# A change to a kernel

A Trainium2 kernel in raw Bass. Each change is traced through the code before it is run; then its result is given, and at the end why.

## The kernel

This version passes the check below. Parts that the changes do not touch are left out, as marked.

~~~python
# ... lines 1 to 4 stand in the diff
F32 = mybir.dt.float32
I32 = mybir.dt.int32
ALU = mybir.AluOpType
ACT = mybir.ActivationFunctionType
AX_X = mybir.AxisListType.X
P = 128
NODES, DIM = 12500, 128
EDGES = 200000
MUL, RBF, HID = 32, 8, 64
CUTOFF = 6.0
EPS = 1e-5
TILES = 6
GROUP = TILES * P
SLOTS = 4
QUAD = SLOTS * GROUP
ITERS = EDGES // QUAD
assert EDGES - ITERS * QUAD <= GROUP
SEGS = 16
SEG = QUAD // SEGS
# ... lines 24 to 26 left out
GROUPS = (ITERS + 1) * SLOTS
OFFSET = [u * GROUP for u in range(SLOTS)]
PAIRS = TILES // 2
META = 5 * TILES
HALVES = 2
NEAR = P // HALVES
# ... lines 33 to 38 stand in the diff
REST = NBLK - STEPS * NB
# ... lines 40 to 45 stand in the diff
SPAN = 4 * CUTOFF
TINY = 2e-5 / SPAN
# ... lines 48 to 53 stand in the diff
def gnn_kernel(nc, x, src, dst, sh, dist, node_vec, sc_ws, sc_wv, lin1_ws, lin1_wv,
               fc_w1, fc_w2, fc_w3, lin2_ws, lin2_wv, alpha_w, out):
    lin_table = nc.dram_tensor("lin_table", [NODES, DIM], F32, kind="Internal").ap()
    near_table = nc.dram_tensor("near_table", [GROUPS * P], F32, kind="Internal").ap()
    key_table = nc.dram_tensor("key_table", [GROUPS * GROUP], F32, kind="Internal").ap()
    def node_rows(table, step):
        return table[bass.ds(step * (NB * P), NB * P), :].rearrange("(b p) d -> p b d", p=P)
    def rest_rows(table, j):
        lo = (STEPS * NB + j) * P
# ... lines 63 to 66 left out
    def padded(b):
        return (b * P + group_blocks()[b][1]) * GROUP > EDGES
    def window_steps(b):
# ... lines 70 to 79 stand in the diff
        agg = sb("agg", [P, (NBLK + 1) * COLS])
        skip = sb("skip", [P, NBLK * DIM])
        ident = sb("ident", [P, P])
        iota1 = sb("iota1", [P, P])
# ... lines 84 to 99 left out
        near_at = sb("near_at", [P, 1])
        win_at = sb("win_at", [P, 1])
        at_lo = sb("at_lo", [P, GROUPS])
        at_hi = sb("at_hi", [P, GROUPS])
# ... lines 104 to 110 stand in the diff
            def sem(name):
                return st.enter_context(nc.semaphore(name))
            XB, HB, OB = 6, 3, 3
            xq = s1("xq", [P, XB, NB, DIM])
# ... lines 115 to 168 left out
            CLEAR_POOL = AGG * 3 // 4
            PIECES = 16
# ... lines 171 to 173 left out
            with nc.Block() as block:
                @block.sync
                def _(sp):
# ... lines 177 to 189 left out
                    def weights():
# ... lines 191 to 200 left out
                        for m in range(3):
# ... lines 202 to 204 left out
                            lo = (1 + MUL, 0, MUL)[m]
# ... lines 206 to 218 left out
                    sp.dma_start(w_lin1[0:MUL, 0:MUL], lin1_ws).then_inc(w_lin1_in, 16)
                    for m in range(3):
                        lo = (m + 1) * MUL
                        sp.dma_start(w_lin1[MUL + m:DIM:3, lo:lo + MUL], lin1_wv).then_inc(w_lin1_in, 16)
                    load_x(3)
                    load_x(4)
# ... lines 225 to 232 stand in the diff
                    sp.wait_ge(weights_zeroed, 6)
                    for n in range(STEPS + 1):
                        if n + 2 + XB <= STEPS:
                            sp.wait_ge(h_ready, n + 3)
# ... lines 237 to 243 stand in the diff
                def _(pool):
                    def normalize(n):
                        pool.wait_ge(mean_ready, n + 1)
                        at_least(pool, transposed, n - 1)
# ... lines 248 to 461 left out
        with ExitStack() as st:
            def s2(name, shape, dt=F32):
                return sb(name, shape, dt, st)
            sems = []
            def sem(name):
# ... lines 467 to 476 stand in the diff
            back = s2("back", [P, 1])
            near_lo = s2("near_lo", [P, GB, HALVES])
            near_node_i = s2("near_node_i", [P, GB, NEAR * HALVES], I32)
            near_key = s2("near_key", [P, GB, NEAR * HALVES])
            near_sums = s2("near_sums", [P, 2, MSG + 1])
            far_hot = s2("far_hot", [P, SLOTS, P])
# ... lines 483 to 493 left out
            lin_sh = s2("lin_sh", [P, TILES, 3, MUL])
            dot = s2("dot", [P, TILES, MUL])
            lin_sh0 = s2("lin_sh0", [P, 2, TILES, DIM])
            w_s = s2("w_s", [P, TILES, MUL])
# ... lines 498 to 505 left out
            ps_meta = st.enter_context(nc.psum_tensor("ps_meta", [P, 512], F32))
            ps_k, ps_quot = ps_meta[:, SLOTS * META:SLOTS * META + SEG], ps_meta[:, 512 - SEG:]
            assert SLOTS * META + 2 * SEG <= 512
# ... lines 509 to 519 stand in the diff
            h1_done, h1_ready, h2_done, h2_ready = sem("h1_done"), sem("h1_ready"), sem("h2_done"), sem("h2_ready")
            w_ready, w_read, msg_ready, sums_ready = sem("w_ready"), sem("w_read"), sem("msg_ready"), sem("sums_ready")
            onehot_ready, lin_sh_ready, dot_ready = sem("onehot_ready"), sem("lin_sh_ready"), sem("dot_ready")
            lin_sh0_ready, w_s_ready, o00_ready, o10_ready = (
# ... lines 524 to 530 stand in the diff
                sem("x_landed"), sem("centered"), sem("rows_turned"), sem("hT_ready"), sem("sc_done"), sem("sc_scaled"), sem("skip_ready"))
            def w_part(i):
# ... lines 533 to 540 stand in the diff
                return ps_slot(u)[:, 4 * TILES:]
# ... lines 542 to 553 stand in the diff
            def skip_block(i, b):
                return STEPS * NB + b if isinstance(i, int) else i * NB + (b - NB)
            KEY_STEPS = HALVES
# ... lines 557 to 562 left out
            def spread_m(ap):
                return ap.unsqueeze(2).to_broadcast([P, TILES, 3, MUL])
            with nc.Fori(0, passes):
# ... lines 566 to 591 stand in the diff
                            sp.dma_start(near_table[b * P * P:(b * P + n) * P].rearrange("(g e) -> g e", e=P), near_key[0:n, b, :]).then_inc(near_out, 16)
                            sp.wait_ge(key_step, KEY_STEPS * (b + 1))
                            sp.dma_start(key_table[b * P * GROUP:(b * P + n) * GROUP].rearrange("(g e) -> g e", e=GROUP),
                                         key_all[0:n, b % 2, :]).then_inc(key_out[b], 16)
# ... lines 596 to 662 stand in the diff
                        def layer1(i, k):
                            i, k = i + k // UNITS, k % UNITS
# ... lines 665 to 668 left out
                            rows = slice(k * 4 * RBF, (k + 1) * 4 * RBF)
# ... lines 670 to 733 left out
                        def body(i, share=False, last=False):
                            for u in range(SLOTS):
                                if share and u == 1:
                                    turn_rows(i)
                                layer3(i, u + 1)
                                near_layer(i, u)
                                if u > 0:
                                    node_layer(i, u - 1)
                                elif not isinstance(i, int) or i > 0:
                                    node_layer(i - 1, SLOTS - 1)
                                if not last or u + 3 <= SLOTS:
                                    layer1(i, u + 3)
                                if not last or u + 2 <= SLOTS:
                                    layer2(i, u + 2)
                                segment_sum(i, u)
                                if share and u == 1:
                                    skip_layer(i)
# ... lines 751 to 756 left out
                        node_layer(ITERS - 1, SLOTS - 1)
                        near_layer(ITERS, 0)
                        segment_sum(ITERS, 0)
# ... lines 760 to 769 stand in the diff
                            act.wait_ge(sine_ready, i + 1)
                            act.activation(frac[:, 1, :], frac[:, 1, :], ACT.Square).then_inc(square_ready, 1)
                        def silu1(i, k):
# ... lines 773 to 775 left out
                            act.activation(h1[:, k % 2, :], ps_h1[:, 0:UNIT], ACT.Silu,
                                           scale=float(RBF ** -0.5)).then_inc(h1_ready, 1)
                        def silu2(i, k):
                            i, k = i + k // UNITS, k % UNITS
                            act.wait_ge(h2_done, i * UNITS + k + 1)
# ... lines 781 to 794 stand in the diff
                            act.wait_ge(near_ready, n + 1)
                            at_least(act, l2_ready, n - 1)
                            act.activation(near_sums[:, u % 2, :], ps_near[:, 0:MSG + 1], ACT.Copy).then_inc(near_copied, 1)
                        def copy_sums(i, u):
                            act.wait_ge(sums_ready, i * SLOTS + u + 1)
                            act.activation(sumT[:, u % 2, :], ps_sumT, ACT.Copy).then_inc(sumT_ready, 1)
# ... lines 801 to 805 left out
                        def copy_rows(i):
                            act.wait_ge(rows_turned, i + 1)
                            blk, rows = skip_rows(i)[-1]
                            act.activation(hT_in[:, 0:blk * P + rows], ps_skip[:, 0:blk * P + rows], ACT.Copy).then_inc(hT_ready, 1)
                        def scale_sc(i):
                            act.wait_ge(sc_done, i + 1)
                            for b, rows in skip_rows(i):
# ... lines 813 to 834 stand in the diff
                                if share and u == 2:
                                    scale_sc(i)
                                if not last or u + 3 <= SLOTS:
                                    silu1(i, u + 3)
                                if not last or u + 2 <= SLOTS:
                                    silu2(i, u + 2)
                                if share and u == 0:
# ... lines 842 to 854 stand in the diff
                    def _(dve):
                        def advance():
                            dve.tensor_scalar(near_at[:], near_at[:], float(NEAR), None, ALU.add).then_inc(state_step, 1)
# ... lines 858 to 881 left out
                        def keys(b):
                            n = group_blocks()[b][1]
                            part = near_key[0:n, b, :]
# ... lines 885 to 888 left out
                            dve.scalar_tensor_tensor(out=part, in0=near_node[0:n, b, :], scalar=win_lo[0:n, b:b + 1], in1=part,
                                                     op0=ALU.is_ge, op1=ALU.mult).then_inc(near_step, 1)
                            if b >= 2:
                                dve.wait_ge(key_out[b - 2], 16)
                            for half in range(HALVES):
                                cols = slice(half * HALF_GROUP, (half + 1) * HALF_GROUP)
# ... lines 895 to 906 stand in the diff
                        keys(0)
                        def fractions(i):
                            dve.wait_ge(far_step, 2 * i + 1)
                            dve.tensor_scalar(far[:], far[:], TINY, FAR, ALU.max, ALU.min).then_inc(far_step, 1)
                            dve.wait_ge(far_step, 2 * i + 2)
                            dve.tensor_scalar(ps_k, far[:], per_turn[:, 0:1], ROUND, ALU.mult, ALU.add).then_inc(k_ready, 1)
# ... lines 913 to 919 left out
                            dve.scalar_tensor_tensor(out=frac[:, 0, :], in0=far[:], scalar=per_turn[:, 0:1], in1=ps_k,
                                                     op0=ALU.mult, op1=ALU.subtract).then_inc(frac_ready, 1)
                        def basis(i):
                            dve.wait_ge(square_ready, i + 1)
                            dve.wait_ge(quot_ready, i + 1)
                            dve.scalar_tensor_tensor(out=ps_quot, in0=frac[:, 1, :], scalar=-1.0, in1=ps_quot,
                                                     op0=ALU.add, op1=ALU.mult).then_inc(cut_ready, 1)
# ... lines 927 to 947 stand in the diff
                                far = dve.memset(far_hot[NEAR:, u, :], 0.0)
                            far.then_inc(far_ready, 1)
                            at_least(dve, near_ready, n - 1)
                            dve.wait_ge(meta_ready, n + 1)
                            dve.tensor_tensor(onehot[:, u % 2, h], iota1[:, 0:NEAR].unsqueeze(1).to_broadcast([P, TILES, NEAR])[:, h],
# ... lines 953 to 959 stand in the diff
                            scaled = lin_sh0[:, u % 2]
                            dve.wait_ge(w_ready, n + 1)
                            dve.wait_ge(lin_sh0_ready, n + 1)
# ... lines 963 to 969 stand in the diff
                            if sooner:
                                accumulate(*sooner)
                            dve.wait_ge(w_s_ready, n + 1)
                            dve.tensor_tensor(o01[:, h], spread_m(w_s[:])[:, h], sh_vec(u)[:, h], ALU.mult).then_inc(msg_ready, 1)
                        def skip_sum(i):
                            dve.wait_ge(sc_scaled, i + 1)
                            if isinstance(i, int):
                                for b, rows in skip_rows(i):
                                    lo = skip_block(i, b) * DIM
                                    last = dve.tensor_tensor(skip[0:rows, lo:lo + DIM], rows_in[0:rows, b, :], x_in[0:rows, b, :], ALU.add)
                            else:
                                last = dve.tensor_tensor(skip[:, bass.ds(skip_block(i, 0) * DIM, NB * DIM)], rows_in[:].rearrange("p b d -> p (b d)"),
                                                         x_in[:].rearrange("p b d -> p (b d)"), ALU.add)
                            last.then_inc(skip_ready, 1)
                        def accumulate(i, u):
# ... lines 985 to 989 left out
                            for k, (part, added) in enumerate(((at_lo, lo_added), (at_hi, agg_ready))):
                                rows = agg[:, bass.ds(blk * COLS + k * COLS, COLS)]
# ... lines 992 to 1033 stand in the diff
                nc.sync.sem_clear(range(sems[0].num, sems[0].num + len(sems)))
                nc.all_engine_barrier()
        with ExitStack() as st:
            def s3(name, shape, dt=F32):
                return sb(name, shape, dt, st)
            def sem(name):
                return st.enter_context(nc.semaphore(name))
            BY_ACT = 3
            count = s3("count", [P, NBLK])
            inv = s3("inv", [P, NBLK])
            scale = s3("scale", [P, NBLK])
# ... lines 1045 to 1061 left out
            with nc.Block() as block:
# ... lines 1063 to 1072 left out
                def _(dve):
# ... lines 1074 to 1083 left out
                    for n in range(STEPS + 1):
                        for j in range(BY_ACT if n < STEPS else 0, blocks(n)):
                            blk, rows = n * NB + j, slice(0, P if n < STEPS else REST_ROWS[j])
                            for part in range(2):
                                last = dve.scalar_tensor_tensor(out=in_parts(result[rows, blk, :])[part], in0=by_parts(whole[rows, blk, 1:COUNT])[part],
# ... lines 1089 to 1130 left out
~~~

## The check

Each version is built for the chip and then run in the instruction-level simulator with its race detector on. The run must end, and the outputs must be finite and agree with the reference within bounds. A version can fail by a data race, a semaphore race, a deadlock, NaN or inf, wrong values, a read of memory that it has not written, or a refusal by the build. The simulator fills memory that was never written with NaN and refuses most reads of bytes that still belong to an earlier tile.

## Change 1, to the kernel above

~~~diff
--- before.py
+++ after.py
@@ -1,4 +1,5 @@
 from contextlib import ExitStack
+from dataclasses import dataclass
 import numpy as np
 import concourse.bass as bass
 from concourse import mybir
@@ -33,6 +34,10 @@
 HALF_GROUP = GROUP // HALVES
 assert HALF_GROUP == UNIT == PAIRS * P
 NO_NODE = 1 << 20
+RING = 3
+BURSTS = (52, 48, 28)
+BATCH = 26
+assert sum(BURSTS) == P
 NBLK = -(-NODES // P)
 NB = 4
 STEPS = NBLK // NB
@@ -40,6 +45,7 @@
 REST_ROWS = [min(P, NODES - (STEPS * NB + j) * P) for j in range(REST)]
 MSG = 8 * MUL
 assert REST == 2 and NB == 4
+assert STEPS % RING == 0 and (ITERS - 2 - STEPS) % RING == 0
 ALPHA, COUNT, COLS = 0, DIM + 1, DIM + 2
 LAST_ROWS = 112
 assert PAIRS * LAST_ROWS >= EDGES - ITERS * QUAD and EDGES - ITERS * QUAD <= HALF_GROUP
@@ -48,6 +54,21 @@
 FAR = 65536.0 / SPAN
 ROUND = 1.5 * 2 ** 23
 TURN = float(np.nextafter(np.float32(2 * np.pi), np.float32(0)))
+@dataclass(frozen=True)
+class Turn:
+    i: object
+    phase: int
+    full: object
+    def ahead(self, k):
+        steps = self.phase + k
+        return Turn(self.i + k, steps % RING, self.full + steps // RING)
+    def by_rows(self):
+        return self.phase == 0 and not (isinstance(self.i, int) and self.i == 0)
+def turn_of(i):
+    return Turn(i, i % RING, i // RING)
+def turn_in(t, first, k):
+    start = turn_of(first)
+    return Turn(RING * t + first, start.phase, t + start.full).ahead(k)
 def at_least(eng, sem, value):
     if not isinstance(value, int) or value > 0:
         eng.wait_ge(sem, value)
@@ -70,10 +91,12 @@
         return sum(8 if padded(k) else 7 for k in range(b))
     def blocks(n):
         return NB if n < STEPS else REST
-    def by_unit(ap):
-        return ap.rearrange("p (h j) -> p h j", h=HALVES)
-    def edges(i, u):
-        return bass.ds(i * QUAD + OFFSET[u], GROUP)
+    def edges(i):
+        return bass.ds(i * QUAD, QUAD)
+    def src_rows(i):
+        return src[edges(i)].rearrange("(u h p j) -> p (u h) j", u=SLOTS, h=HALVES, j=PAIRS)
+    def by_halves(ap):
+        return ap.rearrange("p u (h j) -> p (u h) j", h=HALVES)
     with ExitStack() as top:
         def sb(name, shape, dt=F32, ctx=top):
             return ctx.enter_context(nc.sbuf_tensor(name, shape, dt))
@@ -104,7 +127,7 @@
         blk_f = sb("blk_f", [1, GROUPS])
         blk_i = sb("blk_i", [1, GROUPS], I32)
         passes_i = sb("passes_i", [1, 1], I32)
-        src_ix = sb("src_ix", [P, SLOTS, TILES], I32)
+        src_ix = sb("src_ix", [P, RING, SLOTS, TILES], I32)
         with ExitStack() as st:
             def s1(name, shape, dt=F32):
                 return sb(name, shape, dt, st)
@@ -225,8 +248,7 @@
                     load_x(5)
                     for b, n in group_blocks():
                         sp.dma_start(dst_i[0:n, b, :], dst[b * P * GROUP:(b * P + n) * GROUP].rearrange("(g e) -> g e", e=GROUP)).then_inc(dst_in[b], 16)
-                    for u in range(SLOTS):
-                        sp.dma_start(by_unit(src_ix[:, u, :]), src[edges(0, u)].rearrange("(h p j) -> p h j", h=HALVES, j=PAIRS)).then_inc(first_src, 16)
+                    sp.dma_start(by_halves(src_ix[:, 0]), src_rows(0)).then_inc(first_src, 16)
                     for n in range(2):
                         sp.wait_ge(h_ready, n + 1)
                         load_x(n + XB)
@@ -237,7 +259,7 @@
                             load_x(n + 2 + XB)
                         load_weights(n)
                         store(n)
-                    sp.wait_ge(first_src, 16 * SLOTS)
+                    sp.wait_ge(first_src, 16)
                     for b in range(OB):
                         sp.wait_ge(lin_stored[b], 16 * (len(range(b, STEPS, OB)) + (REST if b == STEPS % OB else 0)))
                 @block.gpsimd
@@ -467,10 +489,12 @@
                 sems.append(st.enter_context(nc.semaphore(name)))
                 return sems[-1]
             key_all = s2("key_all", [P, 2, GROUP])
-            meta = s2("meta", [P, SLOTS, META])
-            near_at_node = s2("near_at_node", [P, SLOTS])
-            lin_g = s2("lin_g", [P, SLOTS, TILES, DIM])
-            dist_in = s2("dist_in", [P, SEG])
+            harm = s2("harm", [P, RING, SLOTS, 4 * TILES])
+            key_of = s2("key_of", [P, RING, SLOTS, TILES])
+            near_at_node = s2("near_at_node", [P, RING, SLOTS])
+            lin_g = s2("lin_g", [P, SLOTS * TILES + 1, DIM])
+            row_ix = s2("row_ix", [1, P], I32)
+            dist_in = s2("dist_in", [P, RING, SEG])
             far = s2("far", [P, SEG])
             turn_half = s2("turn_half", [P, SEG])
             wrap = s2("wrap", [P, 1])
@@ -509,11 +533,15 @@
             ps_l2 = ps_sums[:, MSG:MSG + COLS]
             key_step = sem("key_step")
             key_out = [sem(f"key_out{b}") for b in range(GB)]
-            src_in = [sem(f"src_in{u}") for u in range(SLOTS)]
-            key_in = [sem(f"key_in{u}") for u in range(SLOTS)]
-            harm_in = [sem(f"harm_in{u}") for u in range(SLOTS)]
+            src_in = [sem(f"src_in{c}") for c in range(RING)]
+            key_in = [sem(f"key_in{c}") for c in range(RING)]
+            harm_in = [sem(f"harm_in{c}") for c in range(RING)]
+            near_in = [sem(f"near_in{c}") for c in range(RING)]
+            dist_landed = [sem(f"dist_landed{c}") for c in range(RING)]
+            row_ix_in = sem("row_ix_in")
+            row_landed = [sem(f"row_landed{k}") for k in range(len(BURSTS))]
             gathered = [sem(f"gathered{u}") for u in range(SLOTS)]
-            dist_landed, far_step, blk_ready = sem("dist_landed"), sem("far_step"), sem("blk_ready")
+            far_step, blk_ready = sem("far_step"), sem("blk_ready")
             far_set = sem("far_set")
             square_ready, cut_ready, half_ready = sem("square_ready"), sem("cut_ready"), sem("half_ready")
             k_ready, frac_ready, sine_ready, rbf_ready = sem("k_ready"), sem("frac_ready"), sem("sine_ready"), sem("rbf_ready")
@@ -524,7 +552,6 @@
                 sem("lin_sh0_ready"), sem("w_s_ready"), sem("o00_ready"), sem("o10_ready"))
             lo_added, agg_ready, meta_ready = sem("lo_added"), sem("agg_ready"), sem("meta_ready")
             near_ready, near_copied, sumT_ready, l2_ready = sem("near_ready"), sem("near_copied"), sem("sumT_ready"), sem("l2_ready")
-            near_in = [sem(f"near_in{u}") for u in range(SLOTS)]
             recip_done, quot_ready = sem("recip_done"), sem("quot_ready")
             state_step, near_step, near_out, far_ready, harm_ready = sem("state_step"), sem("near_step"), sem("near_out"), sem("far_ready"), sem("harm_ready")
             x_landed, centered, rows_turned, hT_ready, sc_done, sc_scaled, skip_ready = (
@@ -533,8 +560,22 @@
                 return ps_w[:, 0:TILES * P].rearrange("p (t w c) -> p t w c", t=TILES, c=MUL)[:, :, i, :]
             def held(i):
                 return slice(0, TILES, HALVES) if isinstance(i, int) and i == ITERS else slice(0, TILES)
-            def landed(i):
-                return 16 * (TILES * ITERS + PAIRS) if isinstance(i, int) and i == ITERS else 16 * TILES * (i + 1)
+            def landed(s, u):
+                if isinstance(s.i, int) and s.i == ITERS:
+                    return 16 * (TILES * ITERS + PAIRS)
+                return 16 * (TILES * (s.i + 1) - (s.full if u == SLOTS - 1 else 0))
+            def wait_rows(eng, s, u):
+                eng.wait_ge(gathered[u], landed(s, u))
+                if u == SLOTS - 1 and s.by_rows():
+                    for k, rows in enumerate(BURSTS):
+                        eng.wait_ge(row_landed[k], 16 * rows * s.full)
+            def slot_tiles(s, u):
+                first = u * TILES + (1 if u == SLOTS - 1 and s.by_rows() else 0)
+                return lin_g[:, first:first + TILES]
+            def loads(s):
+                return 16 * (s.full + 1)
+            def src_loads(s):
+                return 16 * (s.full + (1 if s.phase else 0))
             def ps_slot(u):
                 return ps_meta[:, u * META:(u + 1) * META]
             def ps_key(u):
@@ -542,12 +583,12 @@
             def harm_col(t):
                 return 4 * (t % HALVES * PAIRS + t // HALVES)
             def sh_vec(u):
-                harm = ps_slot(u)[:, 0:4 * TILES].rearrange("p (t m) -> p t m", m=4)
-                return harm[:, :, 1:4].unsqueeze(3).to_broadcast([P, TILES, 3, MUL])
-            def lin_s(u):
-                return lin_g[:, u, :, 0:MUL]
-            def lin_v(u):
-                return lin_g[:, u, :, MUL:].rearrange("p t (m c) -> p t m c", m=3)
+                in_psum = ps_slot(u)[:, 0:4 * TILES].rearrange("p (t m) -> p t m", m=4)
+                return in_psum[:, :, 1:4].unsqueeze(3).to_broadcast([P, TILES, 3, MUL])
+            def lin_s(s, u):
+                return slot_tiles(s, u)[:, :, 0:MUL]
+            def lin_v(s, u):
+                return slot_tiles(s, u)[:, :, MUL:].rearrange("p t (m c) -> p t m c", m=3)
             REST_X = 16 * REST
             def skip_rows(i):
                 return [(b, REST_ROWS[b]) for b in range(REST)] if isinstance(i, int) else [(b, P) for b in range(NB)]
@@ -566,26 +607,40 @@
                 with nc.Block() as block:
                     @block.sync
                     def _(sp):
-                        def load_src(i, u):
-                            sp.dma_start(by_unit(src_ix[:, u, :]), src[edges(i, u)].rearrange("(h p j) -> p h j", h=HALVES, j=PAIRS)).then_inc(src_in[u], 16)
-                        def load_harm(i, u):
-                            sp.dma_start(by_unit(meta[:, u, 0:4 * TILES]), sh[edges(i, u), :].rearrange("(h p j) m -> p h (j m)", h=HALVES, j=PAIRS)).then_inc(harm_in[u], 16)
-                        def load_key(i, u):
-                            sp.dma_start(meta[:, u, 4 * TILES:], key_table[edges(i, u)].rearrange("(p t) -> p t", t=TILES)).then_inc(key_in[u], 16)
-                        def load_dist(i):
-                            part = dist[bass.ds(i * QUAD, QUAD)].rearrange("(s c) -> s c", c=SEG)
-                            sp.dma_start(dist_in[:], part.unsqueeze(1).to_broadcast([SEGS, RBF, SEG])).then_inc(dist_landed, 16)
-                        def load_near(i, u):
-                            sp.dma_start(near_at_node[:, u:u + 1], near_table[bass.ds((i * SLOTS + u) * P, P)].rearrange("(p o) -> p o", o=1)).then_inc(near_in[u], 16)
+                        def load_src(s):
+                            sp.dma_start(by_halves(src_ix[:, s.phase]), src_rows(s.i)).then_inc(src_in[s.phase], 16)
+                        def load_harm(s):
+                            sp.dma_start(harm[:, s.phase].rearrange("p u (h k) -> p (u h) k", h=HALVES),
+                                         sh[edges(s.i), :].rearrange("(u h p j) m -> p (u h) (j m)", u=SLOTS, h=HALVES, j=PAIRS)).then_inc(harm_in[s.phase], 16)
+                        def load_key(s):
+                            sp.dma_start(key_of[:, s.phase], key_table[edges(s.i)].rearrange("(u p t) -> p u t", u=SLOTS, t=TILES)).then_inc(key_in[s.phase], 16)
+                        def load_near(s):
+                            sp.dma_start(near_at_node[:, s.phase], near_table[bass.ds(s.i * (SLOTS * P), SLOTS * P)].rearrange("(u p) -> p u", p=P),
+                                         allow_slow_non_contiguous=True).then_inc(near_in[s.phase], 16)
+                        def load_dist(s):
+                            part = dist[edges(s.i)].rearrange("(s c) -> s c", c=SEG)
+                            sp.dma_start(dist_in[:, s.phase], part.unsqueeze(1).to_broadcast([SEGS, RBF, SEG])).then_inc(dist_landed[s.phase], 16)
                         def load_rest():
                             for b, rows in skip_rows(0):
                                 sp.dma_start(x_in[0:rows, b], rest_rows(x, b)).then_inc(x_landed, 16)
                         def load_step(n):
                             sp.dma_start(x_in[:], node_rows(x, n)).then_inc(x_landed, 16)
-                        load_dist(0)
+                        def load_row_ix(s):
+                            last_tile = src[bass.ds(s.i * QUAD + (QUAD - HALF_GROUP), HALF_GROUP)].rearrange("(p j) -> j p", j=PAIRS)[PAIRS - 1:PAIRS, :]
+                            sp.dma_start(row_ix[:], last_tile, allow_slow_non_contiguous=True).then_inc(row_ix_in, 16)
+                        def fetch_rows(k):
+                            first = sum(BURSTS[:k])
+                            for lo in range(first, first + BURSTS[k], BATCH):
+                                hi = min(lo + BATCH, first + BURSTS[k])
+                                _, nodes = nc.values_load_multi_w_load_instructions(
+                                    row_ix[0:1, lo:hi], engines=[mybir.EngineType.SP], min_val=0, max_val=NODES - 1,
+                                    skip_runtime_bounds_check_because="edges name nodes of the table")
+                                for p, node in zip(range(lo, hi), nodes):
+                                    sp.dma_start(lin_g[p:p + 1, SLOTS * TILES, :], lin_table[bass.ds(node, 1), :]).then_inc(row_landed[k], 16)
+                        load_dist(turn_of(0))
                         load_rest()
-                        for u in range(SLOTS):
-                            load_harm(0, u)
+                        load_harm(turn_of(0))
+                        load_src(turn_of(1))
                         def store_keys(b):
                             n = group_blocks()[b][1]
                             sp.wait_ge(near_step, NEAR_STEPS[b])
@@ -596,67 +651,84 @@
                         store_keys(0)
                         sp.wait_ge(near_out, 16)
                         sp.wait_ge(key_out[0], 16)
-                        for u in range(SLOTS):
-                            load_key(0, u)
-                            load_near(0, u)
+                        load_key(turn_of(0))
+                        load_near(turn_of(0))
+                        load_dist(turn_of(1))
+                        load_row_ix(turn_of(RING))
                         for b in range(1, GB):
                             store_keys(b)
                         sp.wait_ge(near_out, 16 * GB)
                         for b in range(1, GB):
                             sp.wait_ge(key_out[b], 16)
-                        sp.wait_ge(quot_ready, 1)
-                        load_dist(1)
-                        def body(i, share):
-                            for u in range(SLOTS):
-                                sp.wait_ge(gathered[u], 16 * TILES * (i + 1))
-                                load_src(i + 1, u)
-                                if u == 0:
-                                    sp.wait_ge(quot_ready, i + 2)
-                                    load_dist(i + 2)
-                                sp.wait_ge(msg_ready, i * SLOTS + u + 1)
-                                load_key(i + 1, u)
-                                load_near(i + 1, u)
-                                load_harm(i + 1, u)
-                                if u == 3 and share:
-                                    sp.wait_ge(skip_ready, i + 1)
-                                    load_step(i)
-                        body(0, share=True)
-                        with sp.Fori(1, STEPS) as i:
-                            body(i, share=True)
-                        with sp.Fori(STEPS, ITERS) as i:
-                            body(i, share=False)
-                        sp.wait_ge(gathered[0], landed(ITERS))
-                        for u in range(SLOTS):
-                            sp.wait_ge(src_in[u], 16 * ITERS)
-                            load_src(0, u)
-                        sp.wait_ge(dist_landed, 16 * (ITERS + 2))
-                        for u in range(SLOTS):
-                            sp.wait_ge(src_in[u], 16 * (ITERS + 1))
-                            sp.wait_ge(key_in[u], 16 * (ITERS + 1))
-                            sp.wait_ge(harm_in[u], 16 * (ITERS + 1))
-                            sp.wait_ge(near_in[u], 16 * (ITERS + 1))
+                        load_key(turn_of(1))
+                        load_near(turn_of(1))
+                        load_harm(turn_of(1))
+                        load_dist(turn_of(2))
+                        def body(s, share):
+                            at_least(sp, msg_ready, s.i * SLOTS)
+                            load_src(s.ahead(2))
+                            if share and not isinstance(s.i, int):
+                                sp.wait_ge(skip_ready, s.i)
+                                load_step(s.i - 1)
+                            sp.wait_ge(quot_ready, s.i + 1)
+                            load_dist(s.ahead(3))
+                            load_harm(s.ahead(2))
+                            load_key(s.ahead(2))
+                            load_near(s.ahead(2))
+                            if not isinstance(s.i, int):
+                                if s.phase == 1:
+                                    sp.wait_ge(row_ix_in, 16 * (s.full + 1))
+                                fetch_rows((s.phase - 1) % RING)
+                                if s.phase == 0:
+                                    load_row_ix(s.ahead(RING))
+                        body(turn_of(0), share=True)
+                        with sp.Fori(0, STEPS // RING) as t:
+                            for k in range(RING):
+                                body(turn_in(t, 1, k), share=True)
+                        with sp.Fori(0, (ITERS - 2 - STEPS) // RING) as t:
+                            for k in range(RING):
+                                body(turn_in(t, 1 + STEPS, k), share=False)
+                        sp.wait_ge(gathered[0], landed(turn_of(ITERS), 0))
+                        sp.wait_ge(gathered[SLOTS - 1], landed(turn_of(ITERS - 1), SLOTS - 1))
+                        sp.wait_ge(src_in[0], src_loads(turn_of(RING * (ITERS // RING))))
+                        load_src(turn_of(0))
+                        sp.wait_ge(row_ix_in, 16 * ((ITERS - 2) // RING + 1))
+                        for c in range(RING):
+                            last = turn_of(ITERS - (ITERS - c) % RING)
+                            sp.wait_ge(src_in[c], src_loads(last) + (0 if c else 16))
+                            sp.wait_ge(key_in[c], loads(last))
+                            sp.wait_ge(harm_in[c], loads(last))
+                            sp.wait_ge(near_in[c], loads(last))
+                            sp.wait_ge(dist_landed[c], loads(turn_of(ITERS + 1 - (ITERS + 1 - c) % RING)))
                         sp.wait_ge(x_landed, REST_X + 16 * STEPS)
                     @block.gpsimd
                     def _(pool):
-                        def gather(i, u, first=False):
+                        def gather(s, u, first=False):
                             if not first:
-                                pool.wait_ge(src_in[u], 16 * i)
-                                pool.wait_ge(w_s_ready, i * SLOTS + u - SLOTS + 1)
+                                if u == 0:
+                                    pool.wait_ge(src_in[s.phase], src_loads(s))
+                                pool.wait_ge(w_s_ready, s.i * SLOTS + u - SLOTS + 1)
                                 pool.nop(nofuse=True)
-                            rows = slice(0, LAST_ROWS if isinstance(i, int) and i == ITERS else P)
-                            for t in range(TILES)[held(i)]:
+                            rows = slice(0, LAST_ROWS if isinstance(s.i, int) and s.i == ITERS else P)
+                            tiles = range(TILES)[held(s.i)]
+                            if u == SLOTS - 1 and s.by_rows():
+                                tiles = tiles[:-1]
+                            for t in tiles:
                                 col = t % HALVES * PAIRS + t // HALVES
                                 pool.indirect_dma_start(
-                                    lin_g[rows, u, t, :], None, lin_table,
-                                    bass.IndirectOffsetOnAxis(ap=src_ix[rows, u, col:col + 1], axis=0)).then_inc(gathered[u], 16)
+                                    slot_tiles(s, u)[rows, t, :], None, lin_table,
+                                    bass.IndirectOffsetOnAxis(ap=src_ix[rows, s.phase, u, col:col + 1], axis=0)).then_inc(gathered[u], 16)
                         for u in range(SLOTS):
-                            gather(0, u, first=True)
-                        with pool.Fori(1, ITERS) as i:
-                            for u in range(SLOTS):
-                                gather(i, u)
-                        gather(ITERS, 0)
+                            gather(turn_of(0), u, first=True)
+                        with pool.Fori(0, (ITERS - 2) // RING) as t:
+                            for k in range(RING):
+                                for u in range(SLOTS):
+                                    gather(turn_in(t, 1, k), u)
                         for u in range(SLOTS):
-                            pool.wait_ge(gathered[u], landed(ITERS if u == 0 else ITERS - 1))
+                            gather(turn_of(ITERS - 1), u)
+                        gather(turn_of(ITERS), 0)
+                        for u in range(SLOTS):
+                            pool.wait_ge(gathered[u], landed(turn_of(ITERS if u == 0 else ITERS - 1), u))
                         pool.dma_reset()
                     @block.tensor
                     def _(pe):
@@ -760,10 +832,10 @@
                         node_layer(ITERS, 0)
                     @block.scalar
                     def _(act):
-                        def distances(i):
-                            act.wait_ge(dist_landed, 16 * (i + 1))
-                            at_least(act, quot_ready, i)
-                            act.activation(far[:], dist_in[:], ACT.Abs, scale=float(1 / SPAN)).then_inc(far_step, 1)
+                        def distances(s):
+                            act.wait_ge(dist_landed[s.phase], loads(s))
+                            at_least(act, quot_ready, s.i)
+                            act.activation(far[:], dist_in[:, s.phase], ACT.Abs, scale=float(1 / SPAN)).then_inc(far_step, 1)
                         def sines(i):
                             act.wait_ge(frac_ready, i + 1)
                             act.activation(frac[:], frac[:], ACT.Sin, scale=TURN).then_inc(sine_ready, 1)
@@ -781,14 +853,15 @@
                             at_least(act, w_ready, i * SLOTS - SLOTS + k + 1)
                             act.activation(h2[:, k, :], ps_h2[:, 0:UNIT], ACT.Silu,
                                            scale=float(HID ** -0.5)).then_inc(h2_ready, 1)
-                        def scale_lin(i, u):
-                            i, u = i + u // SLOTS, u % SLOTS
-                            n = i * SLOTS + u
-                            act.wait_ge(gathered[u], landed(i))
-                            act.wait_ge(harm_in[u], 16 * (i + 1))
+                        def scale_lin(s, u):
+                            s, u = s.ahead(u // SLOTS), u % SLOTS
+                            n = s.i * SLOTS + u
+                            wait_rows(act, s, u)
+                            act.wait_ge(harm_in[s.phase], loads(s))
                             at_least(act, w_s_ready, n - 1)
-                            for j in range(TILES)[held(i)]:
-                                last = act.activation(lin_sh0[:, u % 2, j, :], lin_g[:, u, j, :], ACT.Copy, scale=meta[:, u, harm_col(j):harm_col(j) + 1])
+                            for j in range(TILES)[held(s.i)]:
+                                last = act.activation(lin_sh0[:, u % 2, j, :], slot_tiles(s, u)[:, j, :], ACT.Copy,
+                                                      scale=harm[:, s.phase, u, harm_col(j):harm_col(j) + 1])
                             last.then_inc(lin_sh0_ready, 1)
                         def copy_near(i, u):
                             n = i * SLOTS + u
@@ -813,22 +886,23 @@
                                 last = act.activation(rows_in[0:rows, b, :], ps_skip[0:rows, b * P:(b + 1) * P], ACT.Copy,
                                                       scale=row_scale[0:rows, bass.ds(skip_block(i, b), 1)])
                             last.then_inc(sc_scaled, 1)
-                        distances(0)
+                        distances(turn_of(0))
                         sines(0)
                         silu1(0, 0)
                         silu1(0, 1)
                         silu2(0, 0)
                         silu1(0, 2)
                         silu2(0, 1)
-                        distances(1)
+                        distances(turn_of(1))
                         for u in range(2):
-                            scale_lin(0, u)
-                        def body(i, share=False, last=False):
+                            scale_lin(turn_of(0), u)
+                        def body(s, share=False, last=False):
+                            i = s.i
                             for u in range(SLOTS):
                                 if u == 0:
                                     sines(i + 1)
                                 if u == 1 and not last:
-                                    distances(i + 2)
+                                    distances(s.ahead(2))
                                 copy_near(i, u)
                                 if share and u == 1:
                                     copy_rows(i)
@@ -842,13 +916,15 @@
                                     center(i)
                                 copy_sums(i, u)
                                 if not last or u + 2 <= SLOTS:
-                                    scale_lin(i, u + 2)
-                        body(0, share=True)
-                        with act.Fori(1, STEPS + 1) as i:
-                            body(i, share=True)
-                        with act.Fori(STEPS + 1, ITERS - 1) as i:
-                            body(i)
-                        body(ITERS - 1, last=True)
+                                    scale_lin(s, u + 2)
+                        body(turn_of(0), share=True)
+                        with act.Fori(0, STEPS // RING) as t:
+                            for k in range(RING):
+                                body(turn_in(t, 1, k), share=True)
+                        with act.Fori(0, (ITERS - 2 - STEPS) // RING) as t:
+                            for k in range(RING):
+                                body(turn_in(t, 1 + STEPS, k))
+                        body(turn_of(ITERS - 1), last=True)
                         copy_near(ITERS, 0)
                         copy_sums(ITERS, 0)
                     @block.vector
@@ -895,12 +971,13 @@
                                 keys_of = key_all[0:n, b % 2, :].rearrange("g (e h) -> g h e", h=HALVES)[:, half, :]
                                 dve.tensor_scalar(keys_of, dst_f[0:n, b, cols], near_lo[0:n, b, half:half + 1], None,
                                                   ALU.subtract).then_inc(key_step, 1)
-                        def quotient(i):
+                        def quotient(s):
+                            i = s.i
                             at_least(dve, rbf_ready, i)
                             dve.wait_ge(far_step, 2 * i + 2)
                             dve.reciprocal(ps_quot, far[:]).then_inc(recip_done, 1)
                             dve.wait_ge(recip_done, i + 1)
-                            dve.scalar_tensor_tensor(out=ps_quot, in0=dist_in[:], scalar=CUTOFF, in1=ps_quot,
+                            dve.scalar_tensor_tensor(out=ps_quot, in0=dist_in[:, s.phase], scalar=CUTOFF, in1=ps_quot,
                                                      op0=ALU.is_le, op1=ALU.mult).then_inc(quot_ready, 1)
                         dve.memset(msg[:, :, :, MSG:], 1.0).then_inc(agg_ready, 1)
                         advance()
@@ -927,21 +1004,26 @@
                             at_least(dve, h1_done, i * UNITS)
                             dve.wait_ge(cut_ready, i + 1)
                             dve.tensor_tensor(rbf[:], frac[:, 0, :], ps_quot, ALU.mult).then_inc(rbf_ready, 1)
-                        def products(i, u):
-                            dve.wait_ge(harm_in[u], 16 * (i + 1))
-                            dve.wait_ge(key_in[u], 16 * (i + 1))
-                            dve.wait_ge(near_in[u], 16 * (i + 1))
+                        def products(s, u):
+                            s, u = s.ahead(u // SLOTS), u % SLOTS
+                            i = s.i
+                            if u == 0:
+                                dve.wait_ge(harm_in[s.phase], loads(s))
+                                dve.wait_ge(key_in[s.phase], loads(s))
+                                dve.wait_ge(near_in[s.phase], loads(s))
                             dve.tensor_copy(ps_slot(u)[:, 0:4 * TILES].rearrange("p (j h m) -> p j h m", j=PAIRS, h=HALVES),
-                                            meta[:, u, 0:4 * TILES].rearrange("p (h j m) -> p j h m", h=HALVES, j=PAIRS)).then_inc(harm_ready, 1)
-                            dve.tensor_copy(ps_key(u), meta[:, u, 4 * TILES:]).then_inc(meta_ready, 1)
-                            dve.wait_ge(gathered[u], landed(i))
+                                            harm[:, s.phase, u].rearrange("p (h j m) -> p j h m", h=HALVES, j=PAIRS)).then_inc(harm_ready, 1)
+                            dve.tensor_copy(ps_key(u), key_of[:, s.phase, u]).then_inc(meta_ready, 1)
+                            wait_rows(dve, s, u)
                             h = held(i)
                             dve.wait_ge(harm_ready, i * SLOTS + u + 1)
-                            dve.tensor_tensor(lin_sh[:, h], lin_v(u)[:, h], sh_vec(u)[:, h], ALU.mult).then_inc(lin_sh_ready, 1)
-                        def columns(i, u):
+                            dve.tensor_tensor(lin_sh[:, h], lin_v(s, u)[:, h], sh_vec(u)[:, h], ALU.mult).then_inc(lin_sh_ready, 1)
+                        def columns(s, u):
+                            s, u = s.ahead(u // SLOTS), u % SLOTS
+                            i = s.i
                             n = i * SLOTS + u
                             h = held(i)
-                            far = dve.tensor_scalar(far_hot[:, u, :], iota1[:], near_at_node[:, u:u + 1], None, ALU.is_equal)
+                            far = dve.tensor_scalar(far_hot[:, u, :], iota1[:], near_at_node[:, s.phase, u:u + 1], None, ALU.is_equal)
                             if isinstance(i, int) and i == ITERS:
                                 far.then_inc(far_set, 1)
                                 dve.wait_ge(far_set, 1)
@@ -953,7 +1035,9 @@
                                               ps_key(u).unsqueeze(2).to_broadcast([P, TILES, NEAR])[:, h], ALU.is_equal).then_inc(onehot_ready, 1)
                             dve.wait_ge(lin_sh_ready, n + 1)
                             dve.tensor_reduce(dot[:, h], lin_sh[:, h].rearrange("p t m c -> p t c m"), AX_X, ALU.add).then_inc(dot_ready, 1)
-                        def late(i, u, sooner=None):
+                        def late(s, u, sooner=None):
+                            s, u = s.ahead(u // SLOTS), u % SLOTS
+                            i = s.i
                             n = i * SLOTS + u
                             o00, o11, o01, o10 = message(u)
                             h = held(i)
@@ -963,7 +1047,7 @@
                             dve.tensor_tensor(o10[:, h], scaled[:, h, MUL:].rearrange("p t (m c) -> p t m c", m=3), spread_m(w_part(2))[:, h],
                                               ALU.mult).then_inc(o10_ready, 1)
                             dve.tensor_tensor(o00[:, h], scaled[:, h, 0:MUL], w_part(0)[:, h], ALU.mult).then_inc(o00_ready, 1)
-                            dve.tensor_tensor(w_s[:, h], w_part(1)[:, h], lin_s(u)[:, h], ALU.mult).then_inc(w_s_ready, 1)
+                            dve.tensor_tensor(w_s[:, h], w_part(1)[:, h], lin_s(s, u)[:, h], ALU.mult).then_inc(w_s_ready, 1)
                             dve.wait_ge(dot_ready, n + 1)
                             dve.scalar_tensor_tensor(out=o11[:, h], in0=dot[:, h], scalar=float(3 ** -0.5), in1=w_part(3)[:, h],
                                                      op0=ALU.mult, op1=ALU.mult).then_inc(w_read, 1)
@@ -992,42 +1076,45 @@
                                 dve.scalar_tensor_tensor(out=rows, in0=ps_l2, scalar=part[:, bass.ds(g, 1)],
                                                          in1=rows, op0=ALU.mult, op1=ALU.add).then_inc(added, 1)
                         fractions(0)
-                        quotient(0)
+                        quotient(turn_of(0))
                         basis(0)
                         for b in range(1, GB):
                             keys(b)
                         dve.wait_ge(blk_ready, 1)
-                        products(0, 0)
-                        columns(0, 0)
-                        late(0, 0)
+                        products(turn_of(0), 0)
+                        columns(turn_of(0), 0)
+                        late(turn_of(0), 0)
                         fractions(1)
-                        quotient(1)
-                        products(0, 1)
-                        columns(0, 1)
-                        def body(i, share=False, last=False):
+                        quotient(turn_of(1))
+                        products(turn_of(0), 1)
+                        columns(turn_of(0), 1)
+                        def body(s, share=False, last=False):
+                            i = s.i
                             for u in range(SLOTS):
                                 if u > 0:
                                     sooner = (i, u - 1)
                                 else:
                                     sooner = None if isinstance(i, int) and i == 0 else (i - 1, SLOTS - 1)
-                                late(i + (u + 1) // SLOTS, (u + 1) % SLOTS, sooner)
+                                late(s, u + 1, sooner)
                                 if u == 2 and share:
                                     skip_sum(i)
                                 if u == 2 and not last:
                                     fractions(i + 2)
                                 if not last or u < SLOTS - 1:
-                                    products(i + (u + 2) // SLOTS, (u + 2) % SLOTS)
-                                    columns(i + (u + 2) // SLOTS, (u + 2) % SLOTS)
+                                    products(s, u + 2)
+                                    columns(s, u + 2)
                                 if u == 0:
                                     basis(i + 1)
                                 if u == 3 and not last:
-                                    quotient(i + 2)
-                        body(0, share=True)
-                        with dve.Fori(1, STEPS + 1) as i:
-                            body(i, share=True)
-                        with dve.Fori(STEPS + 1, ITERS - 1) as i:
-                            body(i)
-                        body(ITERS - 1, last=True)
+                                    quotient(s.ahead(2))
+                        body(turn_of(0), share=True)
+                        with dve.Fori(0, STEPS // RING) as t:
+                            for k in range(RING):
+                                body(turn_in(t, 1, k), share=True)
+                        with dve.Fori(0, (ITERS - 2 - STEPS) // RING) as t:
+                            for k in range(RING):
+                                body(turn_in(t, 1 + STEPS, k))
+                        body(turn_of(ITERS - 1), last=True)
                         accumulate(ITERS - 1, SLOTS - 1)
                         accumulate(ITERS, 0)
                 assert [s.num for s in sems] == list(range(sems[0].num, sems[0].num + len(sems)))
~~~

### Trace

1. Hunks in order.
 - Constants RING=3, BURSTS=(52,48,28), BATCH=26, and an assert on trip counts.
 - `Turn` helpers, `src_rows`, `by_halves`, `edges(i)` per QUAD.
 - `src_ix` becomes [P,3,4,6]; `first_src` is one DMA.
 - `meta` splits into `harm` and `key_of`; `near_at_node` is ringed; `lin_g` gains a 25th tile; `row_ix` is added; `dist_in` is ringed.
 - Semaphores become per phase; `row_ix_in` and `row_landed[3]` are added.
 - `landed` now takes `(s, u)`; `wait_rows`, `slot_tiles`, `loads`, `src_loads` are introduced.
 - The SP body is rewritten, with row fetches by register. The Pool, ACT and DVE loops become blocks of three turns.

2. Trip counts. QUAD = 4*768 = 3072, so ITERS = 65. STEPS = 98//4 = 24 and REST = 2. 24%3 = 0 and 65-2-24 = 39, 39%3 = 0, so the assert holds. ACT and DVE run 0, then 1..24, then 25..63, then 64. Pool runs 0, then 21*3 turns 1..63, then 64 and 65. SP runs 0..63. `turn_in(t,1,k)` gives phases 1, 2, 0 with `full` t, t, t+1; `turn_in(t,25,k)` starts at phase 1, full t+8. Both equal i%3 and i//3.

3. Are ring slots overwritten too early? SP body(s) waits `at_least(sp, msg_ready, s.i * SLOTS)` and loads turn s+2, which is the slot of s-1. At s=1 the value is 4: `late(0,3)` has finished. Before it, DVE read harm, key and near in `products`/`columns`, and ACT's harm reads precede `lin_sh0_ready`, which `late` waits for. At s=63 the value is 252 and the slot is that of turn 62. Closed by that wait.

4. `src_ix` goes through the same slots. Its readers are the indirect gathers of s-1, whose completions DVE waited for in `wait_rows` before `late(s-1,3)`. The tail reload of phase 0 follows `gathered[0]` at `landed(turn_of(ITERS),0)`; `gather(65,0)` itself waited for `w_s_ready` 257, which lies beyond every gather of turn 63.

5. `dist_in`: `quot_ready` >= s+1 means `quotient(s)`, its last reader, is done; turn s+3 uses the same slot. At s=0 it waits for 1 and loads turn 3. `quotient(s+1)` is issued in DVE body(s-1), so no cycle arises.

6. Do the semaphore values match? `loads` counts one DMA per phase visit. Phase 0 of `src_in` omits turn 0 because that came under `first_src`; turn 3 wants 16 and turn 63 wants 336, with the reload giving 352 at the end. Turn 65 is phase 2, full 21: 352, from loads 2, 5, ..., 65, which are 22. Dist ends at turn 66, phase 0, 23 loads = 16*(22+1). Apart from the tail reload, each further increment on a phase follows the consumers' waits, through `msg_ready` or `quot_ready`.

7. Gather counts: `by_rows` is true at 3, 6, ..., 63. `gathered[3]` after turn 3 is 16*(24-1); after turn 64 it is 16*(390-21). The gather loop drops t=5, so both agree. The special value for turn 65 serves only u=0, with 112 rows and tiles 0, 2, 4.

8. Which edges does the row path fetch? t=5 has col = 1*3+2 = 5, that is h=1, j=2. `load_row_ix` takes the last 384 edges of the QUAD (u=3, h=1), and row PAIRS-1 = 2. Partition p gets edge 3p+2: a match. `slot_tiles` on a row turn runs 19..24, so t=5 is tile 24, which `fetch_rows` writes at `SLOTS * TILES`. Bursts cover 52+48+28 = 128 partitions, so no NaN partition is left.

9. Is tile 24 overwritten while read? Burst 0 for turn 6 is issued in body(4), after `msg_ready` 16, hence after `late(3,3)`. Its `w_s` read and ACT's scaling are both earlier. Row waits: turn 3 needs 832, 768, 448; turn 63 needs 17472 on burst 0. All bursts for 63 are issued at 61, 62, 63, and none later. The shift of tiles 18..23 against 19..23 stays within u=3, and the gather waits for `w_s_ready` of the previous turn.

10. Deadlock: burst 2 for turn 3 is issued in SP body(3), after `msg_ready` 12, `skip_ready` 3, `quot_ready` 4. DVE issues `late(2,3)` and `skip_sum(2)` in body(2), and `quotient(3)` in body(1). It stalls for the rows only in `products(3,3)`, body(3) u=1. ACT stalls in `scale_lin(3,3)`, also body(3). Moving `load_step(s-1)` to body(s) still covers steps 0..23, and center(i) needs only SP body(i)'s early part. No cycle.

11. `row_ix` reuse: loaded before the loop, read after `row_ix_in` 16*(full+1) at phase 1, and reloaded at phase 0 after `fetch_rows(2)` on the same SP stream, whose register loads precede the DMAs that use them. Loads total 1+21 = 22, and the tail waits 16*(21+1).

12. Out of bounds? At s=63 `load_row_ix` names turn 66: src elements 205440..205823. The old loop read src only to 202752, but dist to 67*3072 = 205824. The length of src is not printed. dist must be padded that far in the passing code, and equal padding of the edge arrays is plausible but not shown. This stays open.

13. Operands: the DMA views of `src`, `sh`, `key_table` and `near_table` have at most three dims and matching shapes ([P,8,3], [P,8,12], [P,4,6], [P,4]); partitions come from dim 0, as the Trainium skill's DMA page demands. The u,h dims merge, being adjacent in DRAM. 26 live SP registers per batch are needed; the Trainium skill does not state the register count. SBUF grows by about 3.7 KiB per partition; the total cannot be formed. Semaphores change by about zero.

14. First turns: `load_src(1)`, harm 0 and 1, key and near 0 and 1, dist 0..2 are issued before the SP loop; key and near of turn 1 follow every `key_out` and the final `near_out` wait. The table covers turn 65: 264 groups = 66*4. `lin_table` is written in the previous phase.

15. Forecast: no race, deadlock or count error follows from the printed lines. The riskiest new access is the row fetch into tile 24, closed by `msg_ready` at `s.i * SLOTS` and the three `row_landed` waits. The residual risks are the prefetch of turn 66 from src, and the registers or space at build.

Verdict before the run: it passes the check (chance of passing: 77 in 100).

### Result

The version was refused by the build.

~~~text
negative_wait: it waits on a semaphore against a negative constant, or a register that may be negative, for which a chip waits for ever: leave such a wait out: ['Activation_tmp_4782', 'Activation_tmp_4937', 'Activation_tmp_5092', 'Activation_tmp_5264', 'Activation_tmp_5377', 'Activation_tmp_5490', 'DVE_tmp_6070', 'DVE_tmp_6350', 'DVE_tmp_6630', 'DVE_tmp_6950
loaded_wait: it waits on a semaphore against a value that is loaded from memory and that nothing bounds; a chip waits for ever on a negative one: load it with value_load(min_val=, max_val=), which asserts them, or wait against max(value, 0): ['Activation_tmp_4782', 'Activation_tmp_4937', 'Activation_tmp_5092', 'Activation_tmp_5264', 'Activation_tmp_5377', 'Activation_tmp_5490', 'DVE_tmp_6070', 'DVE_tmp_6350', 'DVE_tmp_6630', 'DVE_tmp_6950
~~~

## Trying a fix

Both lines of the message name the same waits: six on Activation, then DVE ones, where the text is cut. The Activation numbers step by 155 three times, then by 113: one wait per unrolled turn in each of the two loops. The only new per-turn form there is `wait_rows` at u=3, whose `landed` returns `TILES * (s.i + 1) - s.full`. In a loop both terms are registers: 6*(3t+c) minus t+f. The true value stays positive (23 tiles at turn 3), but likely the check bounds each term apart and loses the range at the subtraction. A repair can give the same count without subtracting a register. Since i = 3*full + phase, it is 17*full + 6*(phase+1). Changing `landed` serves ACT and DVE alike; no other printed wait subtracts a register.

~~~diff
--- before.py
+++ after.py
@@ -564,5 +564,7 @@
                 if isinstance(s.i, int) and s.i == ITERS:
                     return 16 * (TILES * ITERS + PAIRS)
-                return 16 * (TILES * (s.i + 1) - (s.full if u == SLOTS - 1 else 0))
+                if u == SLOTS - 1:
+                    return 16 * ((RING * TILES - 1) * s.full + TILES * (s.phase + 1))
+                return 16 * TILES * (s.i + 1)
             def wait_rows(eng, s, u):
                 eng.wait_ge(gathered[u], landed(s, u))
~~~

The count is unchanged: turn 0 gives 6 tiles, turn 3 gives 17+6 = 23, turn 64 gives 357+12 = 369 = 390-21. The loop form now has only positive factors and sums of t, as `loads` and the `row_landed` waits have, which the visible message does not name. No space or semaphore is added. The remaining risks are a fault in the cut part of the list, the src read for turn 66, and a race in the simulator that the refusal hid. Chance of passing: 80 in 100.

The patched version passed the check.

The run confirms that the new form of `landed` clears both reports; it was not run on a chip. Every wait value is unchanged, so the patch only quiets the check and gives nothing up. Two statements are false. "step by 155 three times, then by 113": the steps are 155, 155, 172, 113, 113. "The only new per-turn form": ACT's `dist_landed` wait is also new, once per turn. No other printed wait needs mending.

## Why change 1 failed

The rule that decides the case is the message's own: a wait may not use a register that may be negative, or a loaded value that nothing bounds. Before the change `landed` returned `16 * TILES * (i + 1)` for a looped turn, one register term with a positive factor, so its sign was plain. Inside a `Fori`, `turn_in` now makes both `s.i` and `s.full` expressions of the loop register `t`, and for u = 3 one is subtracted from the other.

The value itself never goes negative. In the first loop it is 16*(17t + 12 + 6k - c), with c = 1 only at k = 2: 192 at turn 1, 368 at turn 3. The patched form gives the same, and 2368 at turn 25 both ways. It changes no wait's value, yet both reports go, so the build objects to the subtracting form, whose sign it does not establish. How the builder bounds registers, and why it calls this value loaded, is not printed.

On a chip. The build refuses this version, so no program exists and nothing reaches a chip.

The trace in hindsight. Step 7 stopped short: "after turn 64 it is 16*(390-21). The gather loop drops t=5, so both agree." The numbers are right, 5904 at turn 64, but it assumed that a correct value suffices and never asked in what form a looped turn passes it to the wait. Turn 64 is a Python integer; turns 1 to 63 are not. `Turn(RING * t + first, start.phase, t + start.full)` beside `- (s.full if u == SLOTS - 1 else 0)` showed the form. Step 15 then named only the prefetch of turn 66 and the registers or space at build as residual risks, so the verdict was wrong.

Step 13 is also loose: "Semaphores change by about zero" is a net gain of two. Seventeen go (four each of src, key, harm and near, and one `dist_landed`) and nineteen come (five for each of the three phases, `row_ix_in`, three `row_landed`). The bounds left open in step 12 held in the patched version, which keeps `load_row_ix(s.ahead(RING))`.

To carry over. When a change makes a semaphore target depend on loop registers, read the expression's form as well as its values: a register subtracted from a register may be refused as possibly negative even where every trip is positive.
